# A change to a kernel

A Trainium2 kernel in raw Bass. Each change is traced through the code before it is run; then its result is given, and at the end why.

## The inputs

From the reference program:

~~~python
kernel_name = 'mk_seq_preln_d2_jaxref_r8_13ab1d'
~~~

The reference program's inputs, by name, type and shape:

~~~text
L0_attn_q: float32 [4, 256, 512]
L0_attn_w_qkv: float32 [6144, 512]
L0_attn_w_dense: float32 [512, 4096]
L0_ffn_A: float32 [64, 16, 512]
L0_ffn_B: float32 [64, 512, 16]
L0_ffn_Wr: float32 [64, 512]
L1_attn_Wq: float32 [4096, 512]
L1_attn_Wk: float32 [1024, 512]
L1_attn_Wv: float32 [1024, 512]
L1_attn_Wo: float32 [512, 4096]
L1_attn_q_norm_w: float32 [128]
L1_attn_k_norm_w: float32 [128]
L1_ffn_gate_q: int32 [1792, 512]
L1_ffn_gate_absmax: float32 [14336]
L1_ffn_up_q: int32 [1792, 512]
L1_ffn_up_absmax: float32 [14336]
L1_ffn_down_q: int32 [512, 1792]
L1_ffn_down_absmax: float32 [14336]
~~~

## The kernel

This version passes the check below. Parts that the changes do not touch are left out, as marked.

~~~python
import numpy as np
import concourse.bass as bass
from concourse import mybir
from contextlib import ExitStack
F32 = mybir.dt.float32
F32R = mybir.dt.float32r
I32 = mybir.dt.int32
ALU = mybir.AluOpType
ACT = mybir.ActivationFunctionType
AX = mybir.AxisListType
P = 128
BATCH, SEQ, D = 4, 256, 512
TOK = BATCH * SEQ
NT = TOK // P
DC = D // P
HALF = 512
GROUPS, HEADS = 8, 4
HD = 128
EXPERTS, RANK, TOPK = 64, 16, 16
ER = EXPERTS * RANK
EC = ER // P
FF = 1792
MT = FF // P
# ... lines 24 to 30 left out
EARLY = 2 * MT
# ... lines 32 to 41 left out
        up = down = np.float32(v)
        yield up
        for _ in range(count):
# ... lines 45 to 47 left out
    lines = []
# ... lines 49 to 66 left out
def slot_steps(b, rms):
    if rms:
        half, ahead = (0 if b in (1, 2) else 1), (0 if b == 0 else 1)
        tiles = [K, Q0, Q1] if b in (1, 3) else [Q2, Q3, V]
    else:
        half, ahead = (1, 0) if b in (0, 1) else (0, 1)
        tiles = [K, Q0, Q1] if b in (0, 2) else [Q2, Q3, V]
    t = [("tile", x, half, ahead) for x in tiles]
    roots = rms and b in (1, 3)
# ... lines 76 to 95 left out
def first_slot_steps(rms):
    softmax = [[("scores", 0), ("mask", 0), ("max", 0, 0)], [("max", 1, 0), ("exp", 0), ("normalise", 0)], [("exp", 1)]]
    if rms:
        s = [("q_rms", 1, 0), ("tile", Q2, 1, 0)] + softmax[0] + [("w_next", K)] + softmax[1] + [("tile", Q3, 1, 0)]
        s += [("w_next", Q0)] + softmax[2] + [("tile", V, 1, 0), ("normalise", 1), ("q_rms", 1, 1), ("w_next", Q1)]
        return s + [("v_turn", 1)] + [("w_next", X) for X in (Q2, Q3, V)] + [("transpose",)]
    s = softmax[0] + softmax[1][0:1] + [("tile", K, 1, 0)] + softmax[1][1:] + softmax[2] + [("tile", Q0, 1, 0)]
# ... lines 103 to 122 stand in the diff
def lead_steps(rms):
    if rms:
        s = [("norm_stats", [3]), ("tile", K, 0, 0), ("norm_root", [3], "dve"), ("norm_write", 3, "dve")]
        s += [("tile", Q0, 0, 0), ("tile", V, 0, 0), ("k_rms", 0), ("tile", Q1, 0, 0), ("v_turn", 0)]
        s += [("q_rms", 0, 0), ("tile", Q2, 0, 0), ("tile", Q3, 0, 0), ("norm_turn", 3), ("q_rms", 0, 1)]
        s += [("q_rms_turn", 0), ("tile", K, 1, 0), ("roots", 0), ("tile", Q0, 1, 0), ("k_rms", 1)]
        return s + [("tile", Q1, 1, 0), ("k_norm", 0)]
    s = [("norm_stats", list(range(BATCH))), ("norm_root", list(range(BATCH)), "all")]
    s += [("lead_write", "dve", [0, 1, 2]), ("lead_write", "act", [3]), ("lead_turn", [0, 1, 2, 3])]
    s += [("lead_write", "dve", [4, 5]), ("lead_write", "act", [6, 7]), ("warm",), ("tile", K, 0, 0)]
    s += [("lead_turn", [4, 5]), ("tile", Q0, 0, 0), ("lead_turn", [6, 7])]
# ... lines 134 to 145 stand in the diff
SIDE = 2
class Tally:
    def __init__(self):
        self.turns, self.n = 0, 0
    def up(self, by=1):
        self.n += by
    def value(self):
        return self.turns + self.n
# ... lines 154 to 159 left out
        before = self.last[bank]
# ... lines 161 to 167 left out
        for t, by in grows:
            t.turns = i * by
        body(i)
    for (t, by), n in zip(grows, starts):
# ... lines 172 to 175 left out
def build(nc, x_in, w_attn, w_dense, lora_a, lora_wr, lora_b, norm_w, codes, absmax, kept, out):
    with ExitStack() as ctx:
        def sem(name):
            return ctx.enter_context(nc.semaphore(name))
# ... lines 180 to 184 left out
        xt_hi = sb("xt_hi", [P, DC, TOK], F32R)
        xt_lo = sb("xt_lo", [P, DC, TOK], F32R)
# ... lines 187 to 204 left out
        s_ring_free = sem("s_ring_free")
        s_xn = sem("s_xn")
# ... lines 207 to 211 left out
        s_scores = sem("s_scores")
# ... lines 213 to 232 left out
        def mm3(o, l_hi, l_lo, r_hi, r_lo, start=True, stop=True):
            nc.tensor.matmul(o, l_lo, r_hi, start=start, stop=False)
            nc.tensor.matmul(o, l_hi, r_lo, start=False, stop=False)
            return nc.tensor.matmul(o, l_hi, r_hi, start=False, stop=stop)
        def as_f32(ap):
            return ap.bitcast(F32)
        pe_ring, act_ring, dve_ring, pool_ring = Ring(), Ring(), Ring(), Tally()
        ring_banks = [ring[:, 0, :], ring[:, 1, :], turned[:, 2, :, :].rearrange("p a b -> p (a b)")]
        act_hi, dve_hi, dve_chain, pool_chain = Tally(), Tally(), Tally(), Tally()
# ... lines 242 to 253 left out
        def roots(eng, link, y, v, tmp):
# ... lines 255 to 264 left out
        def pe_ring_bank(pe, side=False):
            bank, before = pe_ring.take(side)
            if not isinstance(pe_ring.turns, int) or before > 0:
                pe.wait_ge(s_ring_free, pe_ring.turns + before)
# ... lines 269 to 271 left out
        def act_ring_tile(act, side=False):
            bank, _ = act_ring.take(side)
            act.wait_ge(s_ring_full, act_ring.value())
# ... lines 275 to 278 left out
        def dve_ring_tile(dve, after_hi=False, side=False):
            bank, _ = dve_ring.take(side)
            if after_hi:
                dve_hi.up()
                dve.wait_ge(s_ring_hi, dve_hi.value())
            else:
                dve.wait_ge(s_ring_full, dve_ring.value())
            return ring_banks[bank]
        def dve_ring_free(ins):
            ins.then_inc(s_ring_free, 1)
        s_var = sem("s_var")
        s_shift = sem("s_shift")
        dve_normed, pe_normed, dve_vars, pool_vars, act_shifts = Tally(), Tally(), Tally(), Tally(), Tally()
        def dve_norm_stats(dve, batches):
            tiles = [t for b in batches for t in (2 * b, 2 * b + 1)]
            for t in tiles:
                if dve_normed.n < NT:
                    dve.wait_ge(s_x[t], 16)
                elif t == tiles[0]:
                    dve.wait_ge(s_ring_free, dve_ring.value())
# ... lines 299 to 302 left out
                st = nc.vector.bn_aggr(mv[:, t, :], bn[:, t, :])
            st.then_inc(s_var, 1)
        def norm_root(eng, link, batches):
# ... lines 306 to 313 stand in the diff
                nc.vector.tensor_scalar(xn_of(t), x[:, t, :], mv[:, t, 0:1], rstd[:, t:t + 1],
                                  ALU.subtract, ALU.mult).then_inc(s_xn, 1)
        def dve_norm(dve, step):
            if step[0] == "norm_stats":
                dve_norm_stats(dve, step[1])
                dve_vars.up()
            elif step[0] == "norm_root" and step[2] in ("dve", "all"):
                dve.wait_ge(s_var, dve_vars.value())
                norm_root(nc.vector, dve_link, step[1])
                if step[2] == "all":
                    tiles = slice(2 * step[1][0], 2 * step[1][-1] + 2)
                    nc.vector.scalar_tensor_tensor(shift[:, tiles], mv[:, tiles, 0], -1.0, rstd[:, tiles], ALU.mult,
                                                   ALU.mult).then_inc(s_shift, 1)
            elif step[0] == "norm_write" and step[2] == "dve":
                dve_norm_write(step[1])
            elif step[0] == "norm_turn":
                dve_norm_turn(dve, step[1])
        def pool_norm(pool, step):
            if step[0] == "norm_stats":
                pool_vars.up()
            elif step[0] == "norm_root" and step[2] == "pool":
                pool.wait_ge(s_var, pool_vars.value())
                norm_root(nc.gpsimd, pool_link, step[1])
                tiles = slice(2 * step[1][0], 2 * step[1][-1] + 2)
                pool_link(nc.gpsimd.tensor_tensor(shift[:, tiles], mv[:, tiles, 0], rstd[:, tiles], ALU.mult))
                nc.gpsimd.tensor_scalar(shift[:, tiles], shift[:, tiles], -1.0, 0.0, ALU.mult,
                                        ALU.add).then_inc(s_shift, 1)
            elif step[0] == "norm_turn":
                pool_ring.up(2)
        def pe_norm_turn(pe, b):
            for t in range(2 * b, 2 * b + 2):
                tile = pe_ring_bank(pe)
                pe_normed.up()
                pe.wait_ge(s_xn, pe_normed.value())
                for c in range(DC):
                    ins = nc.tensor.transpose(tile[:, c * P:(c + 1) * P], xn_of(t)[:, c * P:(c + 1) * P],
                                              ident[:, :])
                pe_ring_done(ins)
            xt_at[b] = pe_ring.n
        def act_norm(act, step):
            if step[0] == "norm_root" and step[2] in ("pool", "all"):
                act_shifts.up()
            elif step[0] == "norm_write" and step[2] == "act":
                act.wait_ge(s_shift, act_shifts.value())
                act.wait_ge(s_ring_free, act_ring.value())
                for t in (2 * step[1], 2 * step[1] + 1):
                    nc.scalar.activation(xn[:, t % 2, :], x[:, t, :], ACT.Identity, bias=shift[:, t:t + 1],
                                         scale=rstd[:, t:t + 1]).then_inc(s_xn, 1)
            elif step[0] == "norm_turn":
                act_norm_turn(act, step[1])
        xt_at = [0] * BATCH
# ... lines 365 to 369 left out
        def dve_norm_turn(dve, b):
            for t in range(2 * b, 2 * b + 2):
                tile = dve_ring_tile(dve, after_hi=True)
                at = slice(t * P, (t + 1) * P)
# ... lines 374 to 391 left out
        s_deq = sem("s_dequantised")
        s_kept = sem("s_kept")
        lines = nf4_lines()
        def dequant_buffers(scope, name):
            lv = sb(f"lv_{name}", [P, 8, D], F32, scope)
            deq = sb(f"deq_{name}", [P, 2, D], F32, scope)
            return lv, deq
        def code_buffers(scope, name):
            code = sb(f"code_{name}", [P, 2, D], F32, scope)
            am = sb(f"absmax_{name}", [P, 2, D], F32, scope)
# ... lines 402 to 407 left out
        def pool_centre(pool, count, par, code):
            pool.wait_ge(s_codes[par], 48 * count)
            hold(nc.gpsimd)
            nc.gpsimd.tensor_scalar(code[:, par, :], code[:, par, :].bitcast(I32), -7.0, 1.0, ALU.add,
                                    ALU.mult).then_inc(s_centred, 1)
        def act_lines(act, j, par, half, code, lv):
            if half == 0:
                act.wait_ge(s_centred, j + 1)
            for q in range(4 * half, 4 * half + 4):
                scale, offset = lines[q]
                ins = nc.scalar.activation(lv[:, q, :], code[:, par, :], ACT.Copy, bias=offset, scale=scale)
            ins.then_inc(s_lines, 1)
        def dve_top(dve, j, half, lv):
            at = 4 * half
            dve.wait_ge(s_lines, 2 * j + half + 1)
            dve_link(nc.vector.scalar_tensor_tensor(lv[:, at:at + 2, :], lv[:, at:at + 2, :], 0.0,
                                                    lv[:, at + 2:at + 4, :], ALU.max, ALU.max))
            nc.vector.tensor_tensor(lv[:, at, :], lv[:, at, :], lv[:, at + 1, :], ALU.max).then_inc(s_tops, 1)
        def pool_value(pool, j, par, lv, deq, am):
            pool.wait_ge(s_tops, 2 * j + 2)
            hold(nc.gpsimd)
            pool_link(nc.gpsimd.tensor_tensor(deq[:, par, :], lv[:, 0, :], lv[:, 4, :], ALU.subtract))
            nc.gpsimd.tensor_tensor(deq[:, par, :], deq[:, par, :], am[:, par, :], ALU.mult).then_inc(s_deq, 1)
        RING_TURN = [2 * WT + 2 + 2 * BATCH, 2 * WT + 2 + 2 * BATCH + 2 + 4 + 2 + 2]
        def split_steps(pool, dst_hi, dst_lo, src, sem_done):
            hold(nc.gpsimd)
# ... lines 434 to 440 stand in the diff
            S0 = 32 * layer
            qt_hi = sb(f"qt_hi{layer}", [P, HEADS, TOK], F32R, scope)
            qt_lo = sb(f"qt_lo{layer}", [P, HEADS, TOK], F32R, scope)
            qt_f = sb(f"qt_f{layer}", [P, HEADS, BATCH, P], F32, scope)
# ... lines 445 to 450 left out
            p1 = sb(f"p1{layer}", [P, HEADS, SEQ], F32, scope)
# ... lines 452 to 454 left out
            ot_lo = sb(f"ot_lo{layer}", [P, 2, HEADS, P], F32R, scope)
            negmax = sb(f"negmax{layer}", [P, 2, HEADS], F32, scope)
            bias = sb(f"bias{layer}", [P, 2, HEADS], F32, scope)
# ... lines 458 to 463 stand in the diff
                k_raw = sb("k_raw", [P, 2, HALF], F32, scope)
                sumsq = xn
                ms = sb("ms", [P, HALF // P, ROWS], F32, scope)
                ms_tmp = sb("ms_tmp", [P, HALF // P, ROWS], F32, scope)
# ... lines 468 to 470 left out
            if not rms:
                lv, deq = dequant_buffers(scope, "early")
                code, am = code_buffers(scope, "early")
# ... lines 474 to 484 left out
            def pe_lead(pe, step):
                if step[0] == "lead_turn":
                    for t in step[1]:
# ... lines 488 to 491 left out
                        for c in range(DC):
                            at = slice(c * P, (c + 1) * P)
# ... lines 494 to 520 left out
            def pe_steps(pe, steps, g, b):
                n = None if b is None else S0 + 4 * g + b
                pe_ring.last = [pe_ring.n] * 3
                for step in steps:
# ... lines 525 to 593 left out
                    elif step[0] == "q_rms":
                        _, half, pair = step
# ... lines 596 to 618 left out
                    elif step[0] == "k_norm":
                        tile = pe_ring_bank(pe, side=True)
                        pe_roots.up()
                        pe.wait_ge(s_roots, pe_roots.value())
# ... lines 623 to 627 left out
                    elif step[0] == "transpose":
# ... lines 629 to 633 left out
                        for k in range(2):
                            if k == 1:
                                pe.wait_ge(s_ring_free, pe_ring.turns + pe_ring.last[SIDE])
                            for h in range(HEADS):
                                ins = nc.tensor.transpose(turned[:, 1 + k, h, :],
                                                          p1[:, h, k * P:(k + 1) * P], ident[:, :])
                            ins.then_inc(s_turned, 1)
            def act_steps(act, steps, g, b):
                n = None if b is None else S0 + 4 * g + b
# ... lines 643 to 648 stand in the diff
                        for j in range(3):
                            act.wait_ge(s_turned, 3 * (n - 1) + j + 1)
                            nc.scalar.copy(pt_hi[:, j, :, :], turned[:, j, :, :]).then_inc(s_pt_hi, 1)
                    elif step[0] in NORM_STEPS:
# ... lines 653 to 662 left out
                    elif step[0] == "pv":
                        for k in range(2):
                            act.wait_ge(s_pv, 2 * (n - 1) + k + 1)
                            nc.scalar.copy(ot_hi[:, k, :, :], turned[:, k, :, :]).then_inc(s_ot_hi, 1)
                    elif step[0] == "tile":
                        _, X, half, ahead = step
                        tile = act_ring_tile(act)
                        tile_b = tile.rearrange("p (b s) -> p b s", b=2)
                        cols = slice(half * HALF, (half + 1) * HALF)
                        if X == V:
                            continue
                        if rms:
                            if not isinstance(act_sq.value(), int) or act_sq.value() > 0:
                                act.wait_ge(s_sq_split, act_sq.value())
# ... lines 677 to 695 left out
                    elif step[0] == "ffn_hi":
                        act.wait_ge(s_ring_full, last_slots[1])
                        ffn_hi(act, step[1])
            def dve_steps(dve, steps, g, b):
                n = None if b is None else S0 + 4 * g + b
# ... lines 701 to 706 stand in the diff
                        for j in range(3):
                            dve.wait_ge(s_pt_hi, 3 * (n - 1) + j + 1)
                            nc.vector.tensor_tensor(pt_lo[:, j, :, :], turned[:, j, :, :],
                                                    as_f32(pt_hi[:, j, :, :]), ALU.subtract).then_inc(s_pt_lo, 1)
                    elif step[0] in NORM_STEPS:
                        dve_norm(dve, step)
                    elif step[0] == "mask":
                        of = b + step[1]
                        dve.wait_ge(s_scores, n + step[1] + 1)
# ... lines 716 to 757 left out
                    elif step[0] == "tile":
# ... lines 759 to 769 left out
                        else:
# ... lines 771 to 773 left out
                            hi, lo = (kt_hi[:, cols], kt_lo[:, cols]) if X == K else \
                                (qt_hi[:, X - Q0, cols], qt_lo[:, X - Q0, cols])
                            dve_ring_free(nc.vector.tensor_tensor(lo, tile, as_f32(hi), ALU.subtract))
                    elif step[0] == "v_turn":
                        tile = dve_ring_tile(dve, after_hi=True, side=True)
                        at = slice(4 * step[1], 4 * step[1] + 4)
# ... lines 780 to 795 left out
                    elif step[0] == "roots":
                        half = step[1]
                        dve.wait_ge(s_ring_free, dve_ring.turns + dve_ms[0])
# ... lines 799 to 804 left out
                        nc.vector.tensor_tensor(q_slope[:, half, :, :], ms[:, :, 0:HEADS],
                                                of_group.unsqueeze(1).to_broadcast([P, HALF // P, HEADS]),
                                                ALU.mult).then_inc(s_roots, 1)
                        dve.wait_ge(s_roots, dve_roots.value())
# ... lines 809 to 818 left out
            def pool_steps(pool, steps, g, b, refill=True, final=False):
                if b is not None:
                    squares_used[0] = pool_ring.n
                if b is None and rms:
                    pool_roots.up()
# ... lines 824 to 829 stand in the diff
                        pool_norm(pool, step)
                    if step[0] in ("k_rms", "q_rms"):
                        squares_used[0] = pool_ring.n
                    if step[0] == "tile":
                        _, X, half, ahead = step
                        if rms and X != V:
                            pool_sq.up()
                            part = half if X == K else (half + 1 + X - Q0) % 2
                            pool.wait_ge(s_sq, pool_sq.value())
# ... lines 839 to 841 left out
                        if half == 1 and refill and not held(b, X):
                            pool.wait_ge(s_ring_full, pool_ring.value())
                            pool_split_w(pool, X)
                    elif step[0] == "roots_done":
                        pool_roots.up()
                        pool.wait_ge(s_roots, pool_roots.value())
                    elif step[0] == "w_next" and refill:
                        pool.wait_ge(s_ring_full, pool_ring.value())
                        pool_split_w(pool, step[1])
                    elif step[0] == "k_norm":
                        cols = slice(step[1] * HALF, (step[1] + 1) * HALF)
                        keys = k_raw[:, step[1], :]
                        pool.wait_ge(s_ring_free, pool_ring.value())
# ... lines 855 to 871 left out
            def sp_keep(sp, g, b, final):
                j, par = 4 * g + b - 1, (b - 1) % 2
# ... lines 874 to 892 left out
            def walk(eng, do, grows, pool_like=False):
                xn_lead[0] = p1[:, :, :].rearrange("p h k -> p (h k)").rearrange("p (t d) -> p t d", d=D) if rms else None
                do(eng, lead_steps(rms), 0, None)
                xn_lead[0] = None
                lead2[0] = True
                do(eng, first_slot_steps(rms), 0, 0)
                lead2[0] = False
                last = GROUPS - 1
                def turn(g, **more):
                    for b in (1, 2, 3):
                        do(eng, slot_steps(b, rms), g, b, **more)
                    do(eng, slot_steps(0, rms), g + 1, 0, **more)
                if pool_like:
                    turn_loop(eng, last - 1, grows, turn)
                    turn(last - 1, refill=not rms, final=True)
                else:
                    turn_loop(eng, last, grows, turn)
                if do is pe_steps:
                    last_slots[layer] = pe_ring.n
                for b in (1, 2, 3):
                    do(eng, last_slot_steps(b, rms), last, b)
                do(eng, tail_steps(rms), GROUPS, 0)
# ... lines 915 to 960 left out
        def sp_load_wd(sp, group):
            for h in range(HEADS):
                if not (isinstance(sp_wd.turns, int) and sp_wd.n < 2):
                    sp.wait_ge(s_wd, sp_wd.value() - 1)
# ... lines 965 to 984 left out
        UNITS = ER // 256
        def expert_steps():
            ranks = lambda b: [("ranks", b, u) for u in range(UNITS)]
            def gated(b):
                units = [("gated", b, u) for u in range(UNITS)]
# ... lines 990 to 998 stand in the diff
            s += gated(3) + [("norm_write", 1, "act"), ("out", 2), ("norm_turn", 1)] + norm_begin([2], "pool")
            s += [("norm_write", 2, "act"), ("out", 3), ("norm_turn", 2)]
            return s
        def experts(scope):
            a_hi = sb("a_hi", [P, DC, AW], F32R, scope)
            a_lo = sb("a_lo", [P, DC, AW], F32R, scope)
            ranks = sb("ranks", [P, EC, SEQ], F32, scope)
# ... lines 1006 to 1011 left out
            top = sb("top", [P, 2, 2, 8], F32, scope)
# ... lines 1013 to 1022 left out
            gated = [tuple(w[:, :, :].rearrange("p h d -> p (h d)").rearrange("p (c q) -> p c q", q=SEQ)
                           for w in (wd_hi, wd_lo))]
            gated.append(tuple(sb(f"gated_{name}", [P, EC, SEQ], F32R, scope) for name in ("hi", "lo")))
# ... lines 1026 to 1028 left out
            def piece(step):
                p = step[1]
                if step[0] == "split_b":
                    at = slice(2 * p, 2 * p + 2)
                    return b_raw[:, at, :], b_hi[:, at, :], b_lo[:, at, :], s_lora_raw[1], UNITS + 1 + p + 1
                at = slice(EXPERTS + 256 * (p - 1), EXPERTS + 256 * p) if p else slice(0, EXPERTS)
# ... lines 1035 to 1043 left out
            def pe_steps(eng, steps):
# ... lines 1045 to 1164 left out
            def pool_steps(eng, steps):
                for step in steps:
                    if step[0] == "spread":
                        eng.wait_ge(s_scores, GROUPS * BATCH)
                        ones = ranks[0:EXPERTS, EC // 2:EC, :].rearrange("p c d -> p (c d)")
                        pool_link(nc.gpsimd.memset(ones, 1.0))
                        pool_link(nc.gpsimd.affine_select(out=ones, in_=ones, compare_op=ALU.is_ge, fill=0.0, base=0,
                                                          pattern=[[1, ER]], channel_multiplier=-RANK))
                        pool_link(nc.gpsimd.affine_select(out=ones, in_=ones, compare_op=ALU.is_ge, fill=0.0,
                                                          base=RANK - 1, pattern=[[-1, ER]], channel_multiplier=RANK))
                        nc.gpsimd.tensor_scalar(spread[:, :], ones, 1.0, 0.0, ALU.mult, ALU.add).then_inc(s_spread, 1)
                    elif step[0] == "gated":
                        eng.wait_ge(s_gated_hi, UNITS * step[1] + step[2] + 1)
                        at = slice(2 * step[2], 2 * step[2] + 2)
                        hi, lo = gated[step[1] % 2]
                        nc.gpsimd.tensor_tensor(lo[:, at, :], ranks[:, at, :], as_f32(hi[:, at, :]),
                                                ALU.subtract).then_inc(s_gated_lo, 1)
                    elif step[0] == "scores":
                        pool_ring.up()
                    elif step[0] == "out":
                        pool_ring.up(2)
                        if step[1] == 2:
                            third_out[0] = pool_ring.n
                    elif step[0] in NORM_STEPS:
                        pool_norm(eng, step)
# ... lines 1190 to 1256 left out
        TILES = 6
# ... lines 1258 to 1260 left out
        s_wq = sem("s_wq")
        s_gu = sem("s_gate_up")
        s_silu = sem("s_silu")
        s_h = sem("s_h")
        s_h_hi = sem("s_h_hi")
        s_h_lo = sem("s_h_lo")
        s_dn = sem("s_dn")
        s_added = sem("s_added")
        wq_hi = w_hi[:, :, :, :].rearrange("p t c d -> p t (c d)")
        wq_lo = w_lo[:, :, :, :].rearrange("p t c d -> p t (c d)")
        ffn_in = {}
        def ffn_source(k):
            return ffn_in["stage"][:, k, :] if k < 4 else ffn_in["deq"][:, k - 4, :]
        def ffn_hi(act, k, i=0):
            if k < 4:
                act.wait_ge(s_staged[k], 16 * (i + 1))
            else:
                act.wait_ge(s_deq, EARLY + 2 * i + k - 4 + 1)
            nc.scalar.copy(wq_hi[:, k, :], ffn_source(k)).then_inc(s_wq_hi, 1)
        def ffn_lo(pool, k, i=0):
            pool.wait_ge(s_wq_hi, TILES * i + k + 1)
            hold(nc.gpsimd)
            nc.gpsimd.tensor_tensor(wq_lo[:, k, :], ffn_source(k), as_f32(wq_hi[:, k, :]),
                                    ALU.subtract).then_inc(s_wq, 1)
        def nf4(scope):
            lv, deq = dequant_buffers(scope, "late")
            sg = sb("sg", [P, 2, HALF], F32, scope)
            hf = sb("hf", [P, 2, HALF], F32, scope)
            h_hi = sb("h_hi", [P, 2, TOK], F32R, scope)
            h_lo = sb("h_lo", [P, 2, TOK], F32R, scope)
            sb("up_to_the_second_attention", [P, 14488], F32, scope)
            stage = sb("stage", [P, 4, D], F32, scope)
            code, am = code_buffers(scope, "late")
            ffn_in["stage"], ffn_in["deq"] = stage, deq
            gu = [tuple(turned[:, k, :, :].rearrange("p a b -> p (a b)") for k in range(2)),
                  tuple(scores1[:, k:k + 2, :].rearrange("p a b -> p (a b)") for k in (0, 2))]
            dn = [ring[:, 0, :], ring[:, 1, :], scores0[:, :, :].rearrange("p a b -> p (a b)"),
                  turned[:, 2, :, :].rearrange("p a b -> p (a b)")]
            def tops(par, ahead):
                return [("top", par, 0, ahead), ("top", par, 1, ahead), ("value", par, ahead)]
            def splits(ahead, *tiles):
                return [("hi", k, ahead) for k in tiles] + [("lo", k, ahead) for k in tiles]
# ... lines 1303 to 1307 left out
            def downs(more):
                s = [("down", 0)]
                if more:
                    s = [("centre", 0, 1)] + s + [("lines", 0, 0, 1), ("lines", 0, 1, 1)]
                return s + [("add", 0)] + (tops(0, 1) if more else []) + [("down", 1), ("add", 1)]
# ... lines 1313 to 1328 stand in the diff
                if not isinstance(v, int) or v >= low:
                    eng.wait_ge(s, v)
            def sp(eng):
                def load_codes(n, par):
# ... lines 1333 to 1335 left out
                def codes_after(n):
                    eng.wait_ge(s_deq, EARLY + n - 1)
                def stage_after(i):
                    for k in range(4):
                        eng.wait_ge(s_wq, TILES * (i - 1) + k + 1)
# ... lines 1341 to 1359 left out
                for t in range(NT):
                    eng.wait_ge(s_added, NT * LAST + t + 1)
                    eng.dma_start(out[t * P:(t + 1) * P, :], x[:, t, :]).then_inc(s_out, 16)
                eng.wait_ge(s_out, 16 * NT)
            def slot_used(eng, i, k, ahead):
                if k in (0, 1):
                    eng.wait_ge(s_gu, 2 * (4 * i + 2) + 2)
                elif k in (2, 3):
# ... lines 1368 to 1473 stand in the diff
        last_slots = [0, 0]
        a_scope, b_scope, c_scope, d_scope = ExitStack(), ExitStack(), ExitStack(), ExitStack()
        with a_scope:
# ... lines 1477 to 1485 left out
        def _(pe):
# ... lines 1487 to 1499 left out
        def _(act):
# ... lines 1501 to 1505 left out
        def _(dve):
# ... lines 1507 to 1516 left out
        def _(pool):
# ... lines 1518 to 1598 left out
~~~

## The check

Each version is built for the chip and then run in the instruction-level simulator with its race detector on. The run must end, and the outputs must be finite and agree with the reference within bounds. A version can fail by a data race, a semaphore race, a deadlock, NaN or inf, wrong values, a read of memory that it has not written, or a refusal by the build. The simulator fills memory that was never written with NaN and refuses most reads of bytes that still belong to an earlier tile. The race detector takes semaphore waits and drains, with what follows from them, as order. Queue order serves between TensorE's matmuls and transposes, except in the row-tile case below; on another engine it does not order a compute instruction's write after an earlier compute instruction's read, whatever the distance. It also counts as data races, when nothing orders them, two engines on one PSUM bank and 32-partition quadrant, reads included; two matmuls from different row tiles of one tiling mode into one bank and quadrant; and two Pool instructions in which different Q7 cores both read or both write the same 16 partitions, the cores being counted from each operand's start partition. A wait on an engine's compute instruction covers its earlier compute instructions. Most reads of SBUF or PSUM bytes last written under another tensor's name are refused, padding included.

## Change 1, to the kernel above

~~~diff
--- before.py
+++ after.py
@@ -103,20 +103,20 @@
     return s + [("normalise", 1), ("tile", Q1, 1, 0), ("dq_first",), ("transpose",)]
 def last_slot_steps(b, rms):
     if b == 1 and not rms:
-        return [step for step in slot_steps(1, rms) if step[0][0:3] != "dq_"][:-1] + [("scores", 1), ("transpose",)]
-    s = [("pt_split",)] + ([("norm_write", 0, "act")] if b == 3 else []) + ([("scores", 0)] if b == 1 else [])
+        return [step for step in slot_steps(1, rms) if step[0][0:3] != "dq_"] + [("scores", 1)]
+    s = [("ffn", ("centre", 0, 0))] if rms and b == 3 else []
+    s += [("pt_split",)] + ([("norm_write", 0, "act")] if b == 3 else []) + ([("scores", 0)] if b == 1 else [])
     if rms and b == 1:
-        s += [("q_rms_turn", 1), ("pv",), ("mask", 0)]
+        s += [("q_rms_turn", 1), ("mask", 0), ("pv",), ("max", 0, 0), ("exp", 0), ("max", 1, 0), ("roots", 1), ("normalise", 0)]
+        s += [("exp", 1), ("out", 0), ("k_norm", 1), ("normalise", 1)]
     else:
-        s += [("mask", 0), ("pv",)] + ([("norm_turn", 0)] if b == 3 else [])
-    s += [("max", 0, 0), ("exp", 0), ("max", 1, 0)] + ([("roots", 1)] if rms and b == 1 else [])
-    s += norm_begin([b - 2], "pool") if b >= 2 else []
-    splits = [("expert", ("split_a", p)) for p in range(3)] if b == 3 and not rms else []
-    s += [("normalise", 0), ("exp", 1), ("normalise", 1)] + splits[0:2] + [("out", 0)] + splits[2:3]
+        s += [("mask", 0), ("pv",)] + ([("norm_turn", 0)] if b == 3 else []) + ([("ffn", ("lines", 0, 0, 0))] if rms and b == 3 else [])
+        s += [("max", 0, 0), ("exp", 0), ("max", 1, 0)] + (norm_begin([b - 2], "pool") if b >= 2 else [])
+        splits = [("expert", ("split_a", p)) for p in range(3)] if b == 3 and not rms else []
+        s += [("normalise", 0), ("exp", 1), ("normalise", 1)] + splits[0:2] + [("out", 0)] + splits[2:3]
     if rms and b in (1, 2):
         s += [("ffn_hi", k) for k in (2 * b - 2, 2 * b - 1)] + [("ffn_lo", k) for k in (2 * b - 2, 2 * b - 1)]
-    s += [("out", 1)] + ([("k_norm", 1)] if rms and b == 1 else []) + ([("scores", 1)] if b < 3 else [])
-    return s + [("transpose",)]
+    return s + [("out", 1), ("transpose",)] + ([("scores", 1)] if b < 3 else [])
 def norm_begin(batches, who):
     s = [("norm_stats", batches), ("norm_root", batches, who)]
     return s + ([("norm_write", batches[0], "dve")] if who == "dve" else [])
@@ -134,12 +134,13 @@
     return s + [("tile", x, 0, 0) for x in (Q1, Q2, Q3, V)] + [("v_turn", 0)]
 def tail_steps(rms):
     if rms:
-        s = [("pt_split",), ("norm_write", 1, "act"), ("pv",), ("norm_turn", 1)] + norm_begin([2], "pool")
-        return s + [("out", 0), ("out", 1), ("norm_write", 2, "act")]
+        s = [("pt_split",), ("norm_write", 1, "act"), ("pv",), ("norm_turn", 1), ("ffn", ("lines", 0, 1, 0))]
+        s += norm_begin([2], "pool") + [("ffn", ("top", 0, half, 0)) for half in range(2)] + [("out", 0), ("out", 1)]
+        return s + [("norm_write", 2, "act"), ("ffn", ("value", 0, 0))]
     s = [("pt_split",), ("expert", ("split_a", 3)), ("norm_write", 1, "act"), ("expert", ("spread",))]
-    s += [("expert", ("ranks", 0, 0)), ("pv",), ("norm_turn", 1), ("expert", ("split_a", 4))]
-    s += norm_begin([2], "pool") + [("expert", ("ranks", 0, 1)), ("out", 0), ("out", 1), ("norm_write", 2, "act")]
-    return s
+    s += [("expert", ("ranks", 0, 0)), ("pv",), ("norm_turn", 1), ("expert", ("scores", 0)), ("expert", ("split_a", 4))]
+    s += norm_begin([2], "pool") + [("expert", ("ranks", 0, 1)), ("out", 0), ("expert", ("turn_scores", 0))]
+    return s + [("expert", ("router", 0)), ("out", 1), ("norm_write", 2, "act")]
 RING_STEPS = ("tile", "k_rms", "v_turn", "q_rms", "q_rms_turn", "k_norm", "out")
 LEAD_STEPS = ("lead_write", "lead_turn", "warm")
 NORM_STEPS = ("norm_stats", "norm_root", "norm_write", "norm_turn")
@@ -306,8 +307,10 @@
             tiles = slice(2 * batches[0], 2 * batches[-1] + 2)
             link(eng.tensor_scalar(var_eps[:, tiles], mv[:, tiles, 1], LN_EPS, None, ALU.add))
             roots(eng, link, rstd[:, tiles], var_eps[:, tiles], newton[:, tiles])
-        xn_lead = [None]
+        xn_lead, xn_last = [None], [None]
         def xn_of(t):
+            if t // 2 == BATCH - 1 and xn_last[0] is not None:
+                return xn_last[0][:, t % 2, :]
             return xn[:, t % 2, :] if xn_lead[0] is None else xn_lead[0][:, t % 2, :]
         def dve_norm_write(b):
             for t in (2 * b, 2 * b + 1):
@@ -434,7 +437,7 @@
             pool_link(nc.gpsimd.tensor_scalar(dst_hi, src, 1.0, 0.0, ALU.mult, ALU.add))
             nc.gpsimd.tensor_tensor(dst_lo, src, as_f32(dst_hi), ALU.subtract).then_inc(sem_done, 1)
         ROWS = HEADS + 1
-        behind_first = {}
+        behind_first, behind_second = {}, {}
         def attention(layer, scope):
             rms = layer == 1
             ring_turn = RING_TURN[layer]
@@ -458,6 +461,7 @@
             sums = sb(f"sums{layer}", [P, 2, HEADS], F32, scope)
             rsum = sb(f"rsum{layer}", [P, 2, HEADS], F32, scope)
             if rms:
+                ffn_in["xn_last"] = p1[:, :, :].rearrange("p h k -> p (h k)").rearrange("p (t d) -> p t d", d=D)
                 sq = sb("sq", [P, HALF], F32, scope)
                 sq_hi = sb("sq_hi", [P, 2, HALF], F32R, scope)
                 sq_lo = sb("sq_lo", [P, 2, HALF], F32R, scope)
@@ -643,6 +647,8 @@
                 for step in steps:
                     if step[0] == "expert":
                         behind_first["act"](act, [step[1]])
+                    elif step[0] == "ffn":
+                        behind_second["act"](act, [step[1]], 0)
                     elif step[0] in LEAD_STEPS:
                         act_lead(act, step)
                     elif step[0] == "pt_split":
@@ -701,6 +707,8 @@
                 for step in steps:
                     if step[0] == "expert":
                         behind_first["dve"](dve, [step[1]])
+                    elif step[0] == "ffn":
+                        behind_second["dve"](dve, [step[1]], 0)
                     elif step[0] in LEAD_STEPS:
                         dve_lead(dve, step)
                     elif step[0] == "pt_split":
@@ -824,6 +832,8 @@
                 for step in steps:
                     if step[0] == "expert":
                         behind_first["pool"](pool, [step[1]])
+                    elif step[0] == "ffn":
+                        behind_second["pool"](pool, [step[1]], 0)
                     elif step[0] in RING_STEPS:
                         pool_ring.up()
                     elif step[0] in NORM_STEPS:
@@ -990,9 +1000,11 @@
                 if b == BATCH - 1:
                     return units
                 return [("turn_gates", b), ("scores", b + 1)] + units[0:1] + [("turn_scores", b + 1)] + units[1:]
-            s = [("scores", 0)] + ranks(0)[2:3] + [("turn_scores", 0), ("norm_turn", 2), ("router", 0)]
-            s += norm_begin([3], "pool") + ranks(0)[3:4] + [("norm_write", 3, "act")]
-            s += gated(0) + [("norm_turn", 3), ("router", 1)] + [("split_b", p) for p in range(UNITS)] + ranks(1) + [("out", 0)]
+            s = ranks(0)[2:3] + [("norm_turn", 2)] + norm_begin([3], "pool") + ranks(0)[3:4] + gated(0)
+            s += [("norm_write", 3, "act"), ("router", 1)]
+            for p in range(UNITS):
+                s += [("split_b", p)] + ranks(1)[p:p + 1] + ([("norm_turn", 3)] if p == 1 else [])
+            s += [("out", 0)]
             s += gated(1) + [("router", 2)] + norm_begin([0], "pool") + ranks(2)
             s += [("norm_write", 0, "act"), ("out", 1), ("norm_turn", 0)] + gated(2)
             s += [("router", 3)] + norm_begin([1], "pool") + ranks(3)[0:3] + [("turn_gates", 3)] + ranks(3)[3:4]
@@ -1313,16 +1325,17 @@
             def rest(more):
                 s = half_unit(1) + splits(0, 5) + half_unit(2) + (splits(1, 0, 1) if more else [])
                 return s + half_unit(3) + (splits(1, 2, 3) if more else []) + downs(more)
-            opening = [("centre", 0, 0), ("centre", 1, 0), ("unit", 0), ("lines", 0, 0, 0), ("lines", 0, 1, 0)]
-            opening += [("norm_stats", [3]), ("norm_root", [3], "dve"), ("norm_turn", 2), ("norm_write", 3, "dve")]
-            opening += [("silu", 0), ("h", 0), ("h_hi", 0), ("norm_turn", 3), ("h_lo", 0)]
-            opening += tops(0, 0) + [("unit", 1), ("lines", 1, 0, 0), ("silu", 1), ("top", 1, 0, 0), ("h", 1)]
-            opening += [("h_hi", 1), ("lines", 1, 1, 0), ("h_lo", 1), ("top", 1, 1, 0), ("value", 1, 0)]
+            opening = [("centre", 1, 0), ("unit", 0), ("norm_stats", [3]), ("norm_root", [3], "dve")]
+            opening += [("norm_write", 3, "dve"), ("norm_turn", 2), ("silu", 0), ("h", 0), ("h_hi", 0), ("norm_turn", 3)]
+            opening += [("h_lo", 0), ("unit", 1), ("lines", 1, 0, 0), ("silu", 1), ("h", 1), ("h_hi", 1)]
+            opening += [("lines", 1, 1, 0), ("top", 1, 0, 0), ("h_lo", 1), ("top", 1, 1, 0), ("value", 1, 0)]
             opening += half_unit(2) + splits(0, 4, 5) + splits(1, 0, 1) + half_unit(3) + splits(1, 2, 3) + downs(True)
             middle = [("centre", 1, 0)] + splits(0, 4) + [("unit", 0)] + second_tile(0) + rest(True)
             closing = [("centre", 1, 0)] + splits(0, 4) + [("unit", 0)] + second_tile(0) + rest(False)
             def walk(eng, do, grows=()):
+                xn_last[0] = ffn_in["xn_last"]
                 do(eng, opening, 0)
+                xn_last[0] = None
                 turn_loop(eng, LAST - 1, grows, lambda i: do(eng, middle, i + 1))
                 do(eng, closing, LAST)
             def above(eng, s, v, low=1):
@@ -1368,106 +1381,108 @@
                     eng.wait_ge(s_gu, 2 * (4 * i + 3) + 2)
                 else:
                     above(eng, s_dn, NT * (i + ahead))
+            def act_steps(eng, steps, i):
+                for step in steps:
+                    if step[0] == "silu":
+                        u = 4 * i + step[1]
+                        eng.wait_ge(s_gu, 2 * u + 1)
+                        above(eng, s_h, u - 1)
+                        nc.scalar.activation(sg[:, step[1] % 2, :], gu[step[1] % 2][0],
+                                             ACT.Silu).then_inc(s_silu, 1)
+                    elif step[0] == "h_hi":
+                        u = 4 * i + step[1]
+                        eng.wait_ge(s_h, u + 1)
+                        mm, half = step[1] % 2, step[1] // 2
+                        nc.scalar.copy(h_hi[:, mm, half * HALF:(half + 1) * HALF],
+                                       hf[:, step[1] % 2, :]).then_inc(s_h_hi, 1)
+                    elif step[0] == "lines":
+                        _, par, half, ahead = step
+                        if isinstance(i, int) and i == 0 and (par, half, ahead) == (0, 0, 0):
+                            eng.wait_ge(s_scores, 2 * GROUPS * BATCH)
+                        eng.wait_ge(s_deq, EARLY + 2 * (i + ahead) + par)
+                        act_lines(eng, EARLY + 2 * (i + ahead) + par, par, half, code, lv)
+                    elif step[0] in NORM_STEPS:
+                        act_norm(eng, step)
+                    elif step[0] == "hi":
+                        slot_used(eng, i, step[1], step[2])
+                        ffn_hi(eng, step[1], i + step[2])
             def act(eng):
-                def do(eng, steps, i):
-                    for step in steps:
-                        if step[0] == "silu":
-                            u = 4 * i + step[1]
-                            eng.wait_ge(s_gu, 2 * u + 1)
-                            above(eng, s_h, u - 1)
-                            nc.scalar.activation(sg[:, step[1] % 2, :], gu[step[1] % 2][0],
-                                                 ACT.Silu).then_inc(s_silu, 1)
-                        elif step[0] == "h_hi":
-                            u = 4 * i + step[1]
-                            eng.wait_ge(s_h, u + 1)
-                            mm, half = step[1] % 2, step[1] // 2
-                            nc.scalar.copy(h_hi[:, mm, half * HALF:(half + 1) * HALF],
-                                           hf[:, step[1] % 2, :]).then_inc(s_h_hi, 1)
-                        elif step[0] == "lines":
-                            _, par, half, ahead = step
-                            eng.wait_ge(s_deq, EARLY + 2 * (i + ahead) + par)
-                            act_lines(eng, EARLY + 2 * (i + ahead) + par, par, half, code, lv)
-                        elif step[0] in NORM_STEPS:
-                            act_norm(eng, step)
-                        elif step[0] == "hi":
-                            slot_used(eng, i, step[1], step[2])
-                            ffn_hi(eng, step[1], i + step[2])
-                eng.wait_ge(s_scores, 2 * GROUPS * BATCH)
-                walk(eng, do)
+                walk(eng, act_steps)
+            def pool_steps(eng, steps, i):
+                for step in steps:
+                    if step[0] in NORM_STEPS:
+                        pool_norm(eng, step)
+                    elif step[0] == "centre":
+                        _, par, ahead = step
+                        pool_centre(eng, EARLY // 2 + i + ahead + 1, par, code)
+                    elif step[0] == "value":
+                        _, par, ahead = step
+                        above(eng, s_wq, TILES * (i + ahead - 1) + 4 + par + 1)
+                        pool_value(eng, EARLY + 2 * (i + ahead) + par, par, lv, deq, am)
+                    elif step[0] == "lo":
+                        ffn_lo(eng, step[1], i + step[2])
             def pool(eng):
-                def do(eng, steps, i):
-                    for step in steps:
-                        if step[0] in NORM_STEPS:
-                            pool_norm(eng, step)
-                        elif step[0] == "centre":
-                            _, par, ahead = step
-                            pool_centre(eng, EARLY // 2 + i + ahead + 1, par, code)
-                        elif step[0] == "value":
-                            _, par, ahead = step
-                            above(eng, s_wq, TILES * (i + ahead - 1) + 4 + par + 1)
-                            pool_value(eng, EARLY + 2 * (i + ahead) + par, par, lv, deq, am)
-                        elif step[0] == "lo":
-                            ffn_lo(eng, step[1], i + step[2])
-                walk(eng, do, [(pool_chain, 2)])
+                walk(eng, pool_steps, [(pool_chain, 2)])
+            def dve_steps(eng, steps, i):
+                for step in steps:
+                    if step[0] in NORM_STEPS:
+                        dve_norm(eng, step)
+                    elif step[0] == "h":
+                        u = 4 * i + step[1]
+                        eng.wait_ge(s_silu, u + 1)
+                        eng.wait_ge(s_gu, 2 * u + 2)
+                        nc.vector.tensor_tensor(hf[:, step[1] % 2, :], sg[:, step[1] % 2, :],
+                                                gu[step[1] % 2][1], ALU.mult).then_inc(s_h, 1)
+                    elif step[0] == "h_lo":
+                        u = 4 * i + step[1]
+                        mm, half = step[1] % 2, step[1] // 2
+                        cols = slice(half * HALF, (half + 1) * HALF)
+                        eng.wait_ge(s_h_hi, u + 1)
+                        nc.vector.tensor_tensor(h_lo[:, mm, cols], hf[:, step[1] % 2, :],
+                                                as_f32(h_hi[:, mm, cols]), ALU.subtract).then_inc(s_h_lo, 1)
+                    elif step[0] == "top":
+                        _, par, half, ahead = step
+                        dve_top(eng, EARLY + 2 * (i + ahead) + par, half, lv)
+                    elif step[0] == "add":
+                        for t in range(4 * step[1], 4 * step[1] + 4):
+                            eng.wait_ge(s_dn, NT * i + t + 1)
+                            nc.vector.tensor_tensor(x[:, t, :], x[:, t, :], dn[t % 4], ALU.add).then_inc(s_added, 1)
             def dve(eng):
-                def do(eng, steps, i):
-                    for step in steps:
-                        if step[0] in NORM_STEPS:
-                            dve_norm(eng, step)
-                        elif step[0] == "h":
-                            u = 4 * i + step[1]
-                            eng.wait_ge(s_silu, u + 1)
-                            eng.wait_ge(s_gu, 2 * u + 2)
-                            nc.vector.tensor_tensor(hf[:, step[1] % 2, :], sg[:, step[1] % 2, :],
-                                                    gu[step[1] % 2][1], ALU.mult).then_inc(s_h, 1)
-                        elif step[0] == "h_lo":
-                            u = 4 * i + step[1]
-                            mm, half = step[1] % 2, step[1] // 2
-                            cols = slice(half * HALF, (half + 1) * HALF)
-                            eng.wait_ge(s_h_hi, u + 1)
-                            nc.vector.tensor_tensor(h_lo[:, mm, cols], hf[:, step[1] % 2, :],
-                                                    as_f32(h_hi[:, mm, cols]), ALU.subtract).then_inc(s_h_lo, 1)
-                        elif step[0] == "top":
-                            _, par, half, ahead = step
-                            dve_top(eng, EARLY + 2 * (i + ahead) + par, half, lv)
-                        elif step[0] == "add":
-                            for t in range(4 * step[1], 4 * step[1] + 4):
-                                eng.wait_ge(s_dn, NT * i + t + 1)
-                                nc.vector.tensor_tensor(x[:, t, :], x[:, t, :], dn[t % 4], ALU.add).then_inc(s_added, 1)
-                walk(eng, do, [(dve_chain, 4)])
+                walk(eng, dve_steps, [(dve_chain, 4)])
+            def pe_steps(eng, steps, i):
+                for step in steps:
+                    if step[0] == "unit":
+                        k = step[1]
+                        u, mm, half = 4 * i + k, k % 2, k // 2
+                        cols = slice(half * HALF, (half + 1) * HALF)
+                        if isinstance(i, int) and i == 0 and mm == 0:
+                            eng.wait_ge(s_ring_free, xt_at[2 * half + 1])
+                        above(eng, s_h, u - 1)
+                        for kind in range(2):
+                            w = 2 * mm + kind
+                            if half == 0:
+                                eng.wait_ge(s_wq, TILES * i + w + 1)
+                            for c in range(DC):
+                                at = slice(c * P, (c + 1) * P)
+                                ins = mm3(gu[k % 2][kind], wq_hi[:, w, at], wq_lo[:, w, at], xt_hi[:, c, cols],
+                                          xt_lo[:, c, cols], start=c == 0, stop=c == DC - 1)
+                            ins.then_inc(s_gu, 1)
+                    elif step[0] == "down":
+                        eng.wait_ge(s_h_lo, 4 * i + 2 * step[1] + 2)
+                        if step[1] == 0:
+                            eng.wait_ge(s_wq, TILES * i + TILES)
+                        for t in range(4 * step[1], 4 * step[1] + 4):
+                            above(eng, s_added, NT * i + t - 3)
+                            for mm in range(2):
+                                at = slice(t * P, (t + 1) * P)
+                                ins = mm3(dn[t % 4], h_hi[:, mm, at], h_lo[:, mm, at], wq_hi[:, 4 + mm, :],
+                                          wq_lo[:, 4 + mm, :], start=mm == 0, stop=mm == 1)
+                            ins.then_inc(s_dn, 1)
+                    elif step[0] == "norm_turn":
+                        pe_norm_turn(eng, step[1])
             def pe(eng):
-                def do(eng, steps, i):
-                    for step in steps:
-                        if step[0] == "unit":
-                            k = step[1]
-                            u, mm, half = 4 * i + k, k % 2, k // 2
-                            cols = slice(half * HALF, (half + 1) * HALF)
-                            if isinstance(i, int) and i == 0 and mm == 0:
-                                eng.wait_ge(s_ring_free, xt_at[2 * half + 1])
-                            above(eng, s_h, u - 1)
-                            for kind in range(2):
-                                w = 2 * mm + kind
-                                if half == 0:
-                                    eng.wait_ge(s_wq, TILES * i + w + 1)
-                                for c in range(DC):
-                                    at = slice(c * P, (c + 1) * P)
-                                    ins = mm3(gu[k % 2][kind], wq_hi[:, w, at], wq_lo[:, w, at], xt_hi[:, c, cols],
-                                              xt_lo[:, c, cols], start=c == 0, stop=c == DC - 1)
-                                ins.then_inc(s_gu, 1)
-                        elif step[0] == "down":
-                            eng.wait_ge(s_h_lo, 4 * i + 2 * step[1] + 2)
-                            if step[1] == 0:
-                                eng.wait_ge(s_wq, TILES * i + TILES)
-                            for t in range(4 * step[1], 4 * step[1] + 4):
-                                above(eng, s_added, NT * i + t - 3)
-                                for mm in range(2):
-                                    at = slice(t * P, (t + 1) * P)
-                                    ins = mm3(dn[t % 4], h_hi[:, mm, at], h_lo[:, mm, at], wq_hi[:, 4 + mm, :],
-                                              wq_lo[:, 4 + mm, :], start=mm == 0, stop=mm == 1)
-                                ins.then_inc(s_dn, 1)
-                        elif step[0] == "norm_turn":
-                            pe_norm_turn(eng, step[1])
-                walk(eng, do)
+                walk(eng, pe_steps)
+            behind_second["act"], behind_second["dve"], behind_second["pool"] = act_steps, dve_steps, pool_steps
             return pe, act, dve, pool, sp
         attention_tiles = [0, 0]
         attention_starts, third_out = [0, 0], [0]
~~~

### Trace

1. Hunks in order.
- `last_slot_steps`: layer 0, b=1 now keeps `transpose` before `("scores", 1)`. Layer 1, b=1 gets its own order. Layer 1, b=3 gains `("ffn", ("centre", 0, 0))` and `("lines", 0, 0, 0)`. `transpose` now precedes `("scores", 1)` generally.
- `tail_steps`: layer 1 gains `lines 0,1`, two `top` and a `value` step. Layer 0 gains expert `scores 0`, `turn_scores 0` and `router 0`.
- `xn_of`: batch 3 may go to `xn_last`, a view of `p1` of layer 1.
- `behind_second`: a dictionary through which attention calls the FFN step functions on ACT, DVE and Pool.
- `expert_steps`: its opening loses the moved steps; `norm_write 3` (ACT) and `norm_turn 3` come later.
- `opening`: loses centre 0, lines 0, tops 0 and value 0. DVE `norm_write 3` now stands before `norm_turn 2`.
- The ACT wait on `s_scores` moves into the first `lines` step. The per-engine `do` functions become named ones.

2. Early lines: do they overwrite live attention bytes? `lv_late` is [P, 8, 512] F32, 16384 bytes per partition. `qt_hi` has 4*1024*4 = 16384 bytes too, so an overlap is plausible; the scopes' bases are left out. The step runs with i=0 and (0,0,0), so `eng.wait_ge(s_scores, 2 * GROUPS * BATCH)` asks for 64. Layer 1's last scores step is the b=2 `("scores", 1)`, ahead of b=3 on PE. The wait can be met and covers all PE score reads. The second half (0,1,0) follows on the same ACT queue after that wait.

3. Counts for tile 0: EARLY = 28. `act_lines` has j=28, waits `s_centred` 29, and signals `s_lines`. The DVE tops wait 57 and 58. Pool's value waits `s_tops` 58, and `above(eng, s_wq, 6*(-1)+5)` is -1, so it emits nothing. Centre 0 is on Pool at the head of slot b=3, before lines 0 on ACT, and needs only `s_codes[0]` at 48*15. The SP lines that load those codes are partly left out. On the printed lines there is no cycle: centre, lines, top and value stand in dependency order. Pool's write to `deq` follows DVE's tops, which follow the ACT lines, which follow the scores wait.

4. Names: `behind_second` is called only when the engine bodies run, and is filled at the end of `nf4`. Its call order against those bodies is left out. The passing code already reaches `ffn_in["stage"]` from attention through `ffn_hi`, so `nf4` runs first. `ffn_in["xn_last"]` is set in `attention` when rms, and is read in the FFN `walk`.

5. Bytes of `xn_last`: `p1` is 4*256*4 = 4096 bytes, viewed as (2, 512), which matches two tiles. DVE writes them before PE reads, under the name of `p1`. Could PE still be transposing `p1` for the last slot? DVE's tail `pt_split` waits `s_pt_hi` up to 3*(n-1)+3. ACT gives those only after `act.wait_ge(s_turned, ...)`, so all three transposes have completed. DVE's own `p1` work lies earlier on its queue, though queue order by itself is no order here; its last `p1` results feed those transposes and are covered by the same chain. The memory is free.

6. The semaphore of the same write. `s_xn` is raised by ACT in `act_norm` (`.then_inc(s_xn, 1)`, batch 2, tiles 4 and 5) and by DVE in `dve_norm_write` (batch 3, tiles 6 and 7). PE waits `pe_normed.value()`, one more per tile. Call the count before batch 2 of layer 1 B. PE tile 4 needs B+1, tile 5 B+2, tile 6 B+3, tile 7 B+4.

7. Order before the change: DVE ran `norm_turn 2` and then `norm_write 3`. `dve_norm_turn` takes a ring tile for each t with `after_hi=True`, which follows PE's transposes of tiles 4 and 5, and those follow B+1 and B+2. ACT's two increments thus preceded DVE's two. That wait is what the reordering removes from in front of the write.

8. Order after the change: on DVE, the tail ends with the tops and outs. Next come `norm_stats [3]`, `norm_root [3]` and `norm_write 3`. What does each wait on?
- Stats: `dve.wait_ge(s_ring_free, dve_ring.value())`, a count that ends at `out 1`. ACT's `norm_write 2` waits `s_ring_free` at `act_ring.value()` at the same point, so both are released by the same event and neither orders the other.
- Root: `s_var`, raised by DVE itself, and its own chain.
- Write: no wait; the printed body is only the loop and the `tensor_scalar`.
- The tops' `s_lines` waits name ACT instructions before `norm_write 2`, so they do not cover it.
Four lines of `dve_norm_stats` (299 to 302) are left out and are not guessed at.

9. Could another path order them? ACT's batch 2 additionally needs `s_shift` from Pool's `norm_root [2]`. DVE never waits on that. `s_silu` is first waited on by DVE's `h 0`, after `norm_write 3`. On printed lines ACT's two increments and DVE's two are concurrent. If DVE comes first, `s_xn` reaches B+1 from tile 6 and PE transposes `xn` for tile 4 before ACT has written it. The count cannot tell writers apart.

10. Does timing hide it? DVE does two tiles of statistics and a Newton root first, so ACT probably finishes first in the simulated run. An actual wrong value is unlikely, but the wait at B+1 can be met by an increment from another engine.

11. The experts' move: `norm_write 3` there remains on ACT, as is batch 2's, so those `s_xn` increments share one engine in queue order. `xn_last[0]` is None there, so `xn` is still used, and ACT's wait on `s_ring_free` now covers `norm_turn 2`, which precedes it in the list. `scores 0` moves into the tail after `norm_turn 1`; it keeps its order against `turn_scores 0` and `router 0`. The bodies are left out.

12. The transpose and scores swaps: both are PE steps. `transpose` writes `turned`, and scores write the scores banks. The scores body is left out, so its waits cannot be checked.

13. Layer 1, b=1: `roots 1` precedes `k_norm 1`, and `q_rms_turn 1` precedes `roots 1`, as before. Ring steps are now q_rms_turn, out 0, k_norm, out 1, counted from one shared list on every engine, so the tallies agree.

14. Weighing: the early dequantisation closes on the moved `s_scores` wait, and the `p1` reuse closes on `s_pt_hi`. The `s_xn` increments of ACT (batch 2) and DVE (batch 3) are unordered on every schedule. The forecast is a semaphore race at PE's `s_xn` wait for batch 2; a data race on `xn` would be its consequence only under a less likely timing.

Verdict before the run: it fails with a semaphore race (chance of passing: 19 in 100).

### Result

The version failed with a semaphore race.

~~~text
SemaphoreRace: DVE (I-6836) increments semaphore 114:s_xn from 22 to 23 and is not ordered after PE (I-3268)'s wait for it >= 21, which can be met by Activation (I-4841) (incremented it to 21) and also by this update: on hardware the wait may pass after either.
~~~

## Trying a fix

Steps 6 to 9 found it: B is 20, Activation's I-4841 raises `s_xn` to 21, and DVE's I-6836 raises it from 22 to 23, unordered against PE's wait for 21 (I-3268). DVE must first wait for 22, `3 * NT - 2`, keeping the early write before `norm_turn 2`.

~~~diff
--- before.py
+++ after.py
@@ -329,4 +329,6 @@
                                                    ALU.mult).then_inc(s_shift, 1)
             elif step[0] == "norm_write" and step[2] == "dve":
+                if xn_last[0] is not None:
+                    dve.wait_ge(s_xn, 3 * NT - 2)
                 dve_norm_write(step[1])
             elif step[0] == "norm_turn":
~~~

DVE's two increments now follow both of ACT's, which are the ones that PE's waits for 21 and 22 count. ACT needs only the batch 2 shift and the ring count through `out 1`, both supplied before DVE's new wait, so no cycle shows. The count 22 rests on the message. The remaining risk is a second fault behind this one, in the early lines or the moved expert steps, whose bodies are partly left out. Chance of passing: 76 in 100.

The patched version passed the check.

The pass confirms that the wait for 22 orders DVE's increments after both of ACT's, with no deadlock and no second fault that the check finds; the patched version was not run on a chip. It cures the fault. It gives up the overlap of DVE's batch 3 write with ACT's batch 2 writes, but keeps the write ahead of `norm_turn 2`. Moving `("norm_turn", 2)` back in front would also order them, at the cost of that reordering.

## Why change 1 failed

For a wait for at least a count, an increment that it did not count is safe if it is ordered after the wait, or after the increments that the wait counted. The message asks for the first; the patch supplies the second.

In the passing kernel the same lines were protected by `norm_turn 2`, which stood first. Its `dve_ring_tile(dve, after_hi=True)` waits on `s_ring_hi`, which follows PE's transposes and so PE's waits.

A chip could be harmed (not run). The Trainium skill, in "Trainium Architecture — The Big Picture", says that engines run in parallel and synchronise only through semaphores. An early DVE increment would let PE transpose an `xn` tile that ACT had not written.

The trace in hindsight. The forecast before the run was right. Steps 6 to 9 decided it. Step 11 misleads only by the word "now" in "now covers `norm_turn 2`"; the cover is there, but in the old `expert_steps` that step already preceded `("norm_write", 3, "act")`. Step 8 left open the omitted lines of `dve_norm_stats`; the result shows that no sufficient order came from them. Step 2's overlap of `lv` with `qt_hi` was a guess, and steps 11 and 12 rested on left-out bodies.

To carry over. When a step is moved ahead on one engine, check whether the step it overtook ordered the moved step's semaphore increments after another engine's waits, or after the increments that those waits count. This matters most where two engines increment one counting semaphore.
